# A change to a kernel

A Trainium2 kernel in raw Bass. Each change is traced through the code before it is run; then its result is given, and at the end why.

## The inputs

From the reference program:

~~~python
kernel_name = 'mk_decoder_preln_d2_seqx_r8_5e5c4a'
~~~

The reference program's inputs, by name, type and shape:

~~~text
x: float32 [4, 256, 256]
ctx_512: float32 [4, 256, 64]
L0_attn_q_w: float32 [2048, 256]
L0_attn_q_b: float32 [2048]
L0_attn_k_w: float32 [2048, 256]
L0_attn_k_b: float32 [2048]
L0_attn_v_w: float32 [2048, 256]
L0_attn_v_b: float32 [2048]
L0_attn_a_w: float32 [16, 256]
L0_attn_a_b: float32 [16]
L0_attn_b_w: float32 [16, 256]
L0_attn_b_b: float32 [16]
L0_attn_og_w: float32 [2048, 256]
L0_attn_o_w: float32 [256, 2048]
L0_attn_o_b: float32 [256]
L0_xattn_W_k: float32 [64, 64]
L0_xattn_b_k: float32 [64]
L0_xattn_ln_gamma: float32 [256]
L0_xattn_ln_beta: float32 [256]
L0_ffn_U: float32 [8, 256, 64]
L0_ffn_V: float32 [8, 64, 256]
L0_ffn_W1: float32 [256, 256]
L0_ffn_b1: float32 [256]
L0_ffn_W2: float32 [256, 8]
L0_ffn_b2: float32 [8]
L1_attn_Wqkv_w: float32 [768, 256]
L1_attn_Wqkv_b: float32 [768]
L1_attn_out_w: float32 [256, 256]
L1_attn_out_b: float32 [256]
L1_xattn_Wq: float32 [2048, 256]
L1_xattn_w_kc_q: float32 [16, 128, 192]
L1_xattn_w_kc_kv: float32 [16, 128, 64]
L1_xattn_W_qr: float32 [16, 192, 64]
L1_xattn_W_kr: float32 [16, 64, 64]
L1_xattn_Wo: float32 [256, 2048]
L1_ffn_w_gate: float32 [256, 8]
L1_ffn_w_gate_up: float32 [8, 256, 256]
L1_ffn_w_down: float32 [8, 128, 256]
L1_ffn_w_sh_gate_up: float32 [256, 1024]
L1_ffn_w_sh_down: float32 [512, 256]
~~~

## The kernel

This version passes the check below. Parts that the changes do not touch are left out, as marked.

~~~python
from contextlib import ExitStack, contextmanager
import concourse.bass as bass
from concourse import mybir
F32 = mybir.dt.float32
F32R = mybir.dt.float32r
ALU = mybir.AluOpType
ACT = mybir.ActivationFunctionType
AX_X = mybir.AxisListType.X
ds = bass.ds
P = 128
B, S, D = 4, 256, 256
T = B * S
NT = T // P
KT = D // P
TB = S // P
# ... lines 16 to 37 left out
def ln_before(s, b):
    return 2 * B + WOVEN.index((s, b)) if s in (2, 3) else B * s + b
# ... lines 40 to 123 left out
def decoder(nc, a, out):
    ctx = ExitStack()
    with ctx:
# ... lines 127 to 130 left out
        bank = [ctx.enter_context(nc.psum_tensor(f"bank{n}", [P, 512], F32)) for n in range(8)]
        X = sb("X", [P, NT, D])
        HN = sb("HN", [P, NT, D])
        HT = sb("HT", [P, KT, T])
# ... lines 135 to 137 left out
        ln_mv = sb("ln_mv", [P, NT, 2])
        ln_var = sb("ln_var", [P, NT])
        ln_r = sb("ln_r", [P, NT])
        ln_t = sb("ln_t", [P, NT])
        ln_rstd = sb("ln_rstd", [P, NT])
        ln_none = sb("ln_none", [P, 1])
        half = sb("half", [P, 2 * NT])
        big = sb("big", [P, 16384])
        work = sb("work", [P, 9216])
        o_w = sb("o_w", [P, H0, D])
        b_w = sb("b_w", [P, KT, H0])
        bb_row = sb("bb_row", [P, H0])
        ob_row = sb("ob_row", [P, D])
        mask = sb("mask", [P, P])
        beta = sb("beta", [P, NT, H0])
        bt = work[:, 7 * T:7 * T + 6 * NT * H0].rearrange("p (n c) -> p n c", n=6)
        norm = sb("norm", [P, 4, 2 * NT])
        sumsq = sb("sumsq", [P, 2, 2, NT])
        outT = big[:, :].rearrange("p (h t) -> p h t", h=H0)
        qkT = work[:, 0:2 * T].rearrange("p (n t) -> p n t", n=2)
        qk_tok = work[:, 2 * T:3 * T].rearrange("p (t c) -> p t c", t=4)
        attn = work[:, 3 * T:4 * T].rearrange("p (t i) -> p t i", t=NT)
        v_tok = work[:, 4 * T:6 * T].rearrange("p (j t d) -> p j t d", j=2, t=NT)
        gate = work[:, 6 * T:8 * T].rearrange("p (j t d) -> p j t d", j=2, t=NT)
        tanh_g = work[:, 8 * T:8 * T + 256].rearrange("p (n d) -> p n d", n=2)
        qkv_b = work[:, 8 * T + 256:9 * T].rearrange("p (j c) -> p j c", j=2)
        gated = HN[:, 0:NT // 2, :].rearrange("p (t o) d -> p t o d", t=NT // 2).rearrange("p t o (u d) -> p (t o u) d", u=2)
        w_new = HN[:, NT // 2:NT, :].rearrange("p t d -> p (t d)")
        w_first = o_w[:, 0:KT * 4 * D0 // D, :].rearrange("p h d -> p (h d)")
        sq_out = sb("sq_out", [P, 2, D0])
        PJ = bank[0:3]
        TQ = bank[3][:, :].rearrange("p (n t) -> p n t", n=2)
        SC = [b[:, :].rearrange("p (t i) -> p t i", t=4) for b in bank[4:6]]
        OV = [b[:, :].rearrange("p (t d) -> p t d", t=4) for b in bank[6:8]]
        PRB = bank[6][:, 0:NT * H0]
        ctx_tok = work[:, 3 * T:3 * T + NT * XC].rearrange("p (t c) -> p t c", t=NT)
        ctxT = work[0:XC, 2 * T:3 * T]
        wk_T = sb("wk_T", [XC, XC])
        bk_col = sb("bk_col", [XC, 1])
        bk_row = sb("bk_row", [P, XC])
        kvT = sb("kvT", [XC, T])
        kv = sb("kv", [P, NT, XC])
        cos_k = work[:, 0:2 * XC].rearrange("p (t c) -> p t c", t=TB)
        sin_k = work[:, 2 * XC:4 * XC].rearrange("p (t c) -> p t c", t=TB)
        rot_k = work[:, 4 * XC:4 * XC + NT * XC].rearrange("p (t c) -> p t c", t=NT)
        lat2 = work[:, 5 * T:6 * T].rearrange("p (t c) -> p t c", t=NT)
        lat = sb("lat", [P, NT, XC])
        latT = sb("latT", [P, T])
        x_sim = work[:, 0:1024].rearrange("p (n t j) -> p n t j", n=2, t=TB)
        x_e = work[:, 1024:2048].rearrange("p (n t j) -> p n t j", n=2, t=TB)
        x_oT = work[0:XC, 2048:2560].rearrange("p (n i) -> p n i", n=2)
        x_stat = sb("x_stat", [P, TB, 6])
        x_mv = sb("x_mv", [P, TB, 2])
        x_v = sb("x_v", [P, 4, TB])
        x_nm = sb("x_nm", [P, 2, TB])
        x_sum = sb("x_sum", [P, 2, TB])
        x_rc = sb("x_rc", [P, TB])
        XO = bank[4]
        XS = bank[5][:, :].rearrange("p (t j) -> p t j", t=TB)
        f_b1 = sb("f_b1", [P, KT])
        f_w2 = sb("f_w2", [P, KT, FK])
        f_b2 = sb("f_b2", [P, FK])
        f_h = work[:, 2560:3072].rearrange("p (m t) -> p m t", m=KT)
        f_vx = work[:, 3072:4096].rearrange("p (m t) -> p m t", m=FM)
        f_ax = work[:, 4096:5120].rearrange("p (m t) -> p m t", m=FM)
        f_aT = work[0:FK, 5120:5376]
        f_al = sb("f_al", [P, 4, TB, FK])
        f_st = sb("f_st", [P, 3, TB])
        FH = bank[0][:, :].rearrange("p (m t) -> p m t", m=KT)
        FL = bank[1][:, 0:TB * FK].rearrange("p (t k) -> p t k", t=TB)
# ... lines 208 to 214 stand in the diff
        kc_kv = big[:, 8192:8192 + H2 * XC].rearrange("p (h c) -> p h c", h=H2)
        qr_T = big[0:R2, 9216:9216 + H2 * Q2].rearrange("p (h q) -> p h q", h=H2)
        kr_T = big[0:R2, 12288:12288 + H2 * XC].rearrange("p (h c) -> p h c", h=H2)
        a_b = sb("a_b", [P, 6])
        a_bs = sb("a_bs", [P, 6])
        a_par = sb("a_par", [P, 2])
        aob_row = sb("aob_row", [P, D])
        a_q = work[:, 0:512].rearrange("p (m t) -> p m t", m=KT)
        a_k = work[:, 512:1536].rearrange("p (o m t) -> p o m t", o=2, m=KT)
        a_qn = big[:, 8192:8704].rearrange("p (m t) -> p m t", m=KT)
        a_kn = big[:, 8704:9728].rearrange("p (o m t) -> p o m t", o=2, m=KT)
        a_vT = work[:, 1536:2048].rearrange("p (m t) -> p m t", m=KT)
        a_v = work[:, 2048:2048 + TB * H1 * P].rearrange("p (l h c) -> p l h c", l=TB, h=H1)
        a_vd = [work[:, 2048 + n * HM * P:2048 + n * HM * P + HM * (P + D1)].rearrange("p (h c) -> p h c", h=HM)[:, :, 0:D1]
                for n in range(TB * KT)]
        a_p = work[:, 6272:7808].rearrange("p (n t s) -> p n t s", n=3, t=TB)
        a_cT = HN[:, TB:2 * TB, :]
        a_pT = HN[:, 2 * TB:4 * TB, :].rearrange("p (n l) t -> p n l t", n=2)
        a_nm = sb("a_nm", [P, 3, TB])
        a_sum = sb("a_sum", [P, 3, TB])
        a_rc = sb("a_rc", [P, 3, TB])
        AS = [b[:, :].rearrange("p (t s) -> p t s", t=TB) for b in (bank[2], bank[3], bank[0])]
        AT = [b[:, :].rearrange("p (l t) -> p l t", l=TB) for b in bank[4:6]]
        AC = bank[6:8]
        AB = bank[1][:, :].rearrange("p (m t) -> p m t", m=KT)
        l_q = work[:, 0:1024]
        l_rot = work[0:QH, 1024:3072].rearrange("p (o t) -> p o t", o=2)
        l_pr = work[0:QH, 3072:5120].rearrange("p (n t) -> p n t", n=4)
        l_p = work[:, 6144:7168].rearrange("p (n t l) -> p n t l", n=2, t=TB)
        l_pT = work[:, 7680:8192].rearrange("p (l t) -> p l t", l=TB)
        l_cT = big[:, 8192:16384].rearrange("p (m t) -> p m t", m=H2 // 2)
        g_now = work[0:QH, 8192:8192 + 8 * XC].rearrange("p (o j n c) -> p o j n c", o=2, j=2, n=2)
        l_nm = sb("l_nm", [P, 2, TB])
        l_sum = sb("l_sum", [P, 2, TB])
        l_rc = sb("l_rc", [P, 2, TB])
        LR = bank[2:4]
        LU = bank[4]
        LS = bank[5][:, :].rearrange("p (t l) -> p t l", t=TB)
        LT = bank[6][:, :].rearrange("p (l t) -> p l t", l=TB)
        LC = bank[7][:, :].rearrange("p (n t) -> p n t", n=2)
        e_gate = sb("e_gate", [P, KT, E6])
        e_rev = sb("e_rev", [P, E6])
        e_gu = big[:, 0:4096].rearrange("p (k e f) -> p k e f", k=KT, e=E6)
        e_sgu = big[:, 4096:6144].rearrange("p (k f) -> p k f", k=KT)
        e_dn = big[:, 6144:8192].rearrange("p (e d) -> p e d", e=E6)
        e_r = work[:, 4096:4096 + 6 * NT * E6].rearrange("p (n t e) -> p n t e", n=6, t=NT)
        e_s = sb("e_s", [P, 6, NT])
        e_comb = sb("e_comb", [P, NT, E6])
        e_th = work[:, 2048:2560].rearrange("p (n t) -> p n t", n=2)
        e_sg = work[:, 2560:3072].rearrange("p (n t) -> p n t", n=2)
        e_act = work[:, 3072:3584].rearrange("p (n t) -> p n t", n=2)
        EG = [b[:, :].rearrange("p (g t) -> p g t", g=2) for b in bank[0:2]]
        EY = [b[:, :].rearrange("p (t d) -> p t d", t=TB) for b in bank[2:4]]
        ES = bank[4:6]
        EL = bank[6][:, 0:NT * E6].rearrange("p (t e) -> p t e", t=NT)
        def passing(stack, name, shape, dt=F32):
            return stack.enter_context(nc.sbuf_tensor(name, shape, dt))
        with ExitStack() as early:
            H_hi, H_lo = passing(early, "H_hi", [P, KT, T], F32R), passing(early, "H_lo", [P, KT, T], F32R)
            W_hi, W_lo = [passing(early, n, [P, 2, KT, 4 * D0], F32R) for n in ("W_hi", "W_lo")]
        w5 = sb("w5", [P, 2, KT * K2 + Q2])
        e_sdn = sb("e_sdn", [P, SF, D])
        cos_q = sb("cos_q", [QH, 2, S])
        sin_q = sb("sin_q", [QH, 2, S])
        Gw = sb("Gw", [QH, 2, H2, XC])
        with ExitStack() as mid:
            f_wvu = passing(mid, "f_wvu", [P, 2048])
            gam_row = passing(mid, "gam_row", [P, S])
            bet_row = passing(mid, "bet_row", [P, S])
            f_w1 = passing(mid, "f_w1", [P, KT, D])
# ... lines 285 to 316 left out
        ln_tr = sem("ln_tr")
        ln_ht = sem("ln_ht")
# ... lines 319 to 357 left out
        xo_ok = sem("xo_ok")
# ... lines 359 to 365 left out
        fh_ok = sem("fh_ok")
# ... lines 367 to 377 left out
        fo_read = sem("fo_read")
# ... lines 379 to 491 left out
        def _(pool):
# ... lines 493 to 495 left out
            def ln_power(s, b, place=None):
                at = TB * b if place is None else place
                pool.wait_ge(ln_ve, ln_before(s, b) + 1)
# ... lines 499 to 540 left out
            pool.wait_ge(fo_read, B)
# ... lines 542 to 602 left out
        def _(v):
# ... lines 604 to 616 left out
            def ln_apply(s, b, place=None):
                at = TB * b if place is None else place
                two = slice(at, at + TB)
                v.wait_ge(ln_pw, ln_before(s, b) + 1)
# ... lines 621 to 735 left out
                mask_scores(H0 - 1, n)
            for n in range(2):
                gate_out(H0 - 1, 1, n, True)
            def similarity(b):
                n = b % 2
                v.wait_ge(xs_mm, b + 1)
                if b >= 2:
                    v.wait_ge(xs_exp, b - 1)
                for t in range(TB):
                    ins = nc.vector.bn_stats(x_stat[:, t, :], XS[:, t, :])
                link(ins)
                for t in range(TB):
                    ins = nc.vector.bn_aggr(x_mv[:, t, :], x_stat[:, t, :])
                link(ins)
                nc.vector.tensor_scalar(x_v[:, 0, :], x_mv[:, :, 1], X0_EPS, None, ALU.add).then_inc(xs_ve, 1)
                for t in range(TB):
                    ins = nc.vector.scalar_tensor_tensor(out=x_sim[:, n, t, :], in0=XS[:, t, :],
                                                         scalar=x_mv[:, t, 0:1], in1=gam_row[:, :],
                                                         op0=ALU.subtract, op1=ALU.mult)
                ins.then_inc(xs_free, 1)
                v.wait_ge(xs_pw, b + 1)
                link(nc.vector.scalar_tensor_tensor(out=x_v[:, 2, :], in0=x_v[:, 1, :], scalar=-0.5, in1=x_v[:, 1, :],
                                                    op0=ALU.mult, op1=ALU.mult))
                link(nc.vector.tensor_tensor(x_v[:, 2, :], x_v[:, 2, :], x_v[:, 0, :], ALU.mult))
                link(nc.vector.scalar_tensor_tensor(out=x_v[:, 3, :], in0=x_v[:, 2, :], scalar=1.5, in1=x_v[:, 1, :],
                                                    op0=ALU.add, op1=ALU.mult))
                for t in range(TB):
                    ins = nc.vector.scalar_tensor_tensor(out=x_sim[:, n, t, :], in0=x_sim[:, n, t, :],
                                                         scalar=x_v[:, 3, t:t + 1], in1=bet_row[:, :],
                                                         op0=ALU.mult, op1=ALU.add)
                link(ins)
                nc.vector.tensor_reduce(x_nm[:, n, :], x_sim[:, n], AX_X, ALU.max, negate=True).then_inc(xs_nm, 1)
            def attend_context(b):
                n = b % 2
                v.wait_ge(xs_exp, b + 1)
                link(nc.vector.reciprocal(x_rc[:, :], x_sum[:, n, :]))
                for t in range(TB):
                    ins = nc.vector.scalar_tensor_tensor(out=X[:, TB * b + t, :], in0=x_e[:, n, t, :],
                                                         scalar=x_rc[:, t:t + 1], in1=X[:, TB * b + t, :],
                                                         op0=ALU.mult, op1=ALU.add)
                link(ins)
            def mixture(b):
                wide = [P, TB, FK]
                lg, ex, al = f_al[:, 0], f_al[:, 1], f_al[:, 2]
                v.wait_ge(fl_mm, b + 1)
                link(nc.vector.tensor_tensor(lg, FL, f_b2[:, :].unsqueeze(1).broadcast_to(wide), ALU.add))
                link(nc.vector.tensor_reduce(f_st[:, 0, :], lg, AX_X, ALU.max))
                nc.vector.tensor_tensor(lg, lg, f_st[:, 0, :].unsqueeze(2).broadcast_to(wide), ALU.subtract).then_inc(fl_ex, 1)
                v.wait_ge(fl_e, b + 1)
                link(nc.vector.tensor_reduce(f_st[:, 1, :], ex, AX_X, ALU.add))
                link(nc.vector.reciprocal(f_st[:, 2, :], f_st[:, 1, :]))
                nc.vector.tensor_tensor(al, ex, f_st[:, 2, :].unsqueeze(2).broadcast_to(wide), ALU.mult).then_inc(fl_al, 1)
            def weigh(b):
                for n in range(2):
                    v.wait_ge(fa_mm, 2 * b + n + 1)
                    v.wait_ge(fx_ok, 2 * b + n + 1)
                    nc.vector.tensor_tensor(f_ax[:, 2 * n:2 * n + 2, :], f_vx[:, 2 * n:2 * n + 2, :], FA[n],
                                            ALU.mult).then_inc(fa_ok, 1)
                v.wait_ge(fo_mm, b + 1)
                nc.vector.tensor_tensor(X[:, TB * b:TB * b + TB, :], X[:, TB * b:TB * b + TB, :], FO, ALU.add).then_inc(fo_read, 1)
                v.wait_ge(fo_read, b + 1)
            v.wait_ge(x_bias, 1)
            v.wait_ge(ld_2, 32)
            for t in range(NT):
                v.wait_ge(o_mm, t + 1)
                nc.vector.tensor_tensor(X[:, t, :], X[:, t, :], bank[t % 2][:, 0:D], ALU.add).then_inc(o_read, 1)
                if t % TB == TB - 1:
                    v.wait_ge(o_read, t + 1)
                    ln_rows(1, t // TB)
                    if t // TB >= 2:
# ... lines 806 to 818 stand in the diff
                v.wait_ge(av_tr, b + 1)
                if after:
                    v.wait_ge(ac_mm, KT * b)
                for n in range(TB * KT):
                    ins = nc.vector.tensor_copy(a_vd[n], bank[1][:, n * P:n * P + P].rearrange("p (h c) -> p h c", h=HM))
                ins.then_inc(av_ok, 1)
            def next_keys(b):
                v.wait_ge(a_ok, 3 * b + 2)
                nc.vector.tensor_copy(a_k, a_kn).then_inc(a_now, 1)
            def heads(b, between, more):
                for n in range(H1 + 2):
                    if n < H1:
                        v.wait_ge(as_mm, H1 * b + n + 1)
                        nc.vector.tensor_reduce(a_nm[:, n % 3, :], AS[n % 3], AX_X, ALU.max, negate=True).then_inc(as_nm, 1)
                    if n == 0:
                        value_rows(b, between)
                    if 1 <= n <= H1:
                        v.wait_ge(as_exp, H1 * b + n)
                        nc.vector.reciprocal(a_rc[:, (n - 1) % 3, :], a_sum[:, (n - 1) % 3, :]).then_inc(as_rc, 1)
                    if n == H1 - 1 and more:
                        next_keys(b + 1)
                    if n >= 2 and n % 2:
                        v.wait_ge(at_mm, H1 * b + n - 1)
                        nc.vector.tensor_copy(a_pT[:, 1], AT[1]).then_inc(at_od, 1)
                    if n == LN_AT and between:
                        attend_self(b - 1)
                    if n == LN_AT + 1 and between:
                        ln_stats(4, b - 1, 0)
                    if n == LN_AT + 2 and between:
                        ln_apply(4, b - 1, 0)
            def attend_self(b):
                v.wait_ge(ao_mm, b + 1)
                xb = X[:, ds(TB * b, TB), :]
                link(nc.vector.tensor_tensor(xb, xb, AB, ALU.add))
                v.sem_inc(ao_read, 1)
            v.wait_ge(ld_4, 16 * 7)
            nc.vector.tensor_scalar(a_bs[:, 0:2], a_b[:, 0:2], D1 ** -0.5, None, ALU.mult)
            nc.vector.tensor_scalar(a_bs[:, 2:4], a_b[:, 2:4], a_par[:, 0:1], None, ALU.mult)
            nc.vector.tensor_scalar(a_bs[:, 4:6], a_b[:, 2:4], a_par[:, 1:2], None, ALU.mult).then_inc(consts, 1)
            v.wait_ge(x_bias, 2)
            next_keys(0)
            heads(0, False, True)
            with nc.vector.Fori(1, B - 1) as b, link.over(b, 1, B - 1, 6):
                heads(b, True, True)
            heads(B - 1, True, False)
            attend_self(B - 1)
            ln_rows(4, B - 1, 0)
            def rotate(r, part, after):
                if part == 0:
                    v.wait_ge(lb_mm, r + 1)
                    if after:
                        v.wait_ge(lb_add, r)
                products = ((0, cos_q[:, 0]), (1, sin_q[:, 0]), (1, cos_q[:, 1]), (0, sin_q[:, 1]))
                for n in (2 * part, 2 * part + 1):
                    src, table = products[n]
                    ins = nc.vector.tensor_tensor(l_pr[:, n, :].rearrange("p (b s) -> p b s", b=2),
                                                  LR[src][0:QH, :].rearrange("p (b s) -> p b s", b=2),
                                                  table.unsqueeze(1).broadcast_to([QH, 2, S]), ALU.mult)
                ins.then_inc(lb_rot, 1)
            def row_max(u, n):
                v.wait_ge(ls_mm, u + 1)
                nc.vector.tensor_reduce(l_nm[:, n % 2, :], LS, AX_X, ALU.max, negate=True).then_inc(ls_nm, 1)
            def query_lo(p, r):
                j, c = r // 2, r % 2
                upper, cols = slice(XC, 2 * XC), slice(512 * c, 512 * c + 512)
                v.wait_ge(lu_hi, 4 * p + r + 1)
                nc.vector.tensor_tensor(l_u[upper, j, cols], LU[upper, :], l_u[upper, j, cols].bitcast(F32),
                                        ALU.subtract).then_inc(lu_ok, 1)
            def row_scale(u, n):
                v.wait_ge(ls_exp, u + 1)
# ... lines 889 to 984 left out
        def _(act):
            def ln_columns(s, b, src):
                act.wait_ge(ln_tr, ln_before(s, b) + 1)
                nc.scalar.copy(HT[:, :, ds(S * b, S)], src[:, :].rearrange("p (k t) -> p k t", k=KT)).then_inc(ln_ht, 1)
# ... lines 989 to 993 left out
            for b in range(B):
# ... lines 995 to 1002 left out
                ln_columns(0, b, bank[6 + b % 2])
                act.wait_ge(ln_ht, b + 1)
# ... lines 1005 to 1026 left out
                    nc.scalar.activation(tanh_g[:, t % 2], PJ[t % 3][:, 3 * D0:4 * D0], ACT.Tanh,
                                         scale=0.5).then_inc(tanh_done, 1)
                    if t:
                        squares(h, j, t - 1, after)
                    if t in (3, 5, 7):
                        columns(h, (t - 3) // 2)
                    if after and t == 0:
                        columns(h - 1, 3)
                    if more and t == 1:
                        weights_hi(h + 1, 1 - j, after)
                    if after > 1 and t == 4:
                        head_out(h - 2)
                squares(h, j, NT - 1, after)
            head_columns(0, 0, 0, True)
            for n in range(2):
                act.wait_ge(lat_mm, n + 1)
                nc.scalar.copy(latT[:, 512 * n:512 * n + 512], bank[4 + n][:, :]).then_inc(latT_ok, 1)
            z, m, u, w, lw, c = [bt[:, n, :] for n in range(6)]
            act.wait_ge(bt_abs, 1)
            nc.scalar.activation(u, c, ACT.Exp, scale=-1.0).then_inc(bt_exp, 1)
            act.wait_ge(bt_w, 1)
            nc.scalar.activation(lw, w, ACT.Ln).then_inc(bt_ln, 1)
            head_columns(1, 1, 1, True)
            with nc.scalar.Fori(1, H0 // 2 - 1) as i:
                for j in range(2):
                    head_columns(2 * i + j, j, 2, True)
            head_columns(H0 - 2, 0, 2, True)
            head_columns(H0 - 1, 1, 2, False)
            columns(H0 - 1, 3)
            head_out(H0 - 2)
            head_out(H0 - 1)
            def context_out(b):
                act.wait_ge(xo_mm, b + 1)
                nc.scalar.activation(x_oT[:, b % 2, :], XO[0:XC, 0:S], ACT.Copy, scale=X0_SCALE).then_inc(xo_ok, 1)
            def context_exp(b):
                n = b % 2
                act.wait_ge(xs_nm, b + 1)
                for t in range(TB):
                    ins = nc.scalar.activation(x_e[:, n, t, :], x_sim[:, n, t, :], ACT.Exp, bias=x_nm[:, n, t:t + 1],
                                               accum_out=x_sum[:, n, t:t + 1])
                ins.then_inc(xs_exp, 1)
            def hidden(b):
                act.wait_ge(fh_mm, b + 1)
                for m in range(KT):
                    ins = nc.scalar.activation(f_h[:, m, :], FH[:, m, :], ACT.Relu, bias=f_b1[:, m:m + 1])
                ins.then_inc(fh_ok, 1)
                for n in range(2):
                    act.wait_ge(fx_mm, 2 * b + n + 1)
                    nc.scalar.copy(f_vx[:, 2 * n:2 * n + 2, :], FX[n]).then_inc(fx_ok, 1)
            def mixture_exp(b):
                act.wait_ge(fl_ex, b + 1)
                nc.scalar.activation(f_al[:, 1], f_al[:, 0], ACT.Exp).then_inc(fl_e, 1)
                act.wait_ge(fa_tr, b + 1)
                nc.scalar.copy(f_aT, FT).then_inc(fa_T, 1)
            def keep_G(n):
                act.wait_ge(wp_mm, 2 * n + 1)
                nc.scalar.copy(Gw[:, n // 2, 8 * (n % 2):8 * (n % 2) + 8, :], WP[0:QH, :].rearrange("p (h c) -> p h c", h=8)).then_inc(wp_ok, 1)
            def keep_M(n):
                act.wait_ge(wp_mm, 2 * n + 2)
                nc.scalar.copy(Mw[:, 2 * n:2 * n + 2, :], WP[:, :].rearrange("p (m d) -> p m d", m=2)).then_inc(wp_ok, 1)
            for b in range(B):
                ln_columns(1, b, bank[6 + b % 2])
                if b in (1, 2):
                    context_out(b - 1)
                if b >= 2:
                    context_exp(b - 2)
            for n in range(1, B + 2):
                if n + 1 < B:
                    context_out(n + 1)
                if n >= 2:
# ... lines 1097 to 1111 stand in the diff
                if kind == 0:
                    if after:
                        act.wait_ge(a_now, 2 * b)
                    for m in range(KT):
                        ins = nc.scalar.activation(a_qn[:, m, :], AB[:, m, :], ACT.Identity, bias=a_bs[:, m:m + 1],
                                                   scale=D1 ** -0.5)
                elif kind == 1:
                    for o in range(2):
                        for m in range(KT):
                            ins = nc.scalar.activation(a_kn[:, o, m, :], AB[:, m, :], ACT.Identity,
                                                       bias=a_bs[:, 2 + 2 * o + m:3 + 2 * o + m], scale=a_par[:, o:o + 1])
                else:
                    for m in range(KT):
                        ins = nc.scalar.activation(a_vT[:, m, :], AB[:, m, :], ACT.Identity, bias=a_b[:, 4 + m:5 + m])
                ins.then_inc(a_ok, 1)
            def next_queries(b):
                act.wait_ge(a_ok, 3 * b + 1)
                nc.scalar.copy(a_q, a_qn).then_inc(a_now, 1)
            def context_columns(b, m):
                act.wait_ge(ac_mm, KT * b + m + 1)
                nc.scalar.copy(a_cT[:, m, :], AC[m][:, 0:S]).then_inc(ac_T, 1)
            def head_exps(b, between, more):
                for n in range(H1 + 2):
                    if n == 0 and between:
                        context_columns(b - 1, 1)
                    if more and n in NEXT_AT[0:3]:
                        next_columns(b + 1, NEXT_AT.index(n), True)
                    if n < H1:
                        act.wait_ge(as_nm, H1 * b + n + 1)
                        for t in range(TB):
                            ins = nc.scalar.activation(a_p[:, n % 3, t, :], AS[n % 3][:, t, :], ACT.Exp,
                                                       bias=a_nm[:, n % 3, t:t + 1], accum_out=a_sum[:, n % 3, t:t + 1])
                        ins.then_inc(as_exp, 1)
                    if n == H1 - 1 and more:
                        next_queries(b + 1)
                    if n >= 2 and n % 2 == 0:
                        act.wait_ge(at_mm, H1 * b + n - 1)
                        nc.scalar.copy(a_pT[:, 0], AT[0]).then_inc(at_ev, 1)
                    if n == HM + 3:
                        context_columns(b, 0)
                    if n == LN_AT + 3 and between:
                        ln_columns(4, b - 1, bank[1])
            act.wait_ge(consts, 3)
            for kind in range(3):
                next_columns(0, kind, False)
            next_queries(0)
            head_exps(0, False, True)
            with nc.scalar.Fori(1, B - 1) as b:
                head_exps(b, True, True)
            head_exps(B - 1, True, False)
            context_columns(B - 1, 1)
            ln_columns(4, B - 1, bank[1])
            def query_keys(p, q, c):
                act.wait_ge(l_q_mm, 4 * p + q + 1)
                nc.scalar.copy(l_q[:, 512 * c:512 * c + 512], bank[c][:, :]).then_inc(l_q_ok, 1)
            def query_latents(p, r, use):
                j, c = r // 2, r % 2
                act.wait_ge(lu_mm, 4 * p + r + 1)
                if use:
                    act.wait_ge(ls_mm, 8 * p - 8 + 2 * (2 * c + 1) + j + 1)
                nc.scalar.copy(l_u[:, j, 512 * c:512 * c + 512], LU[:, :]).then_inc(lu_hi, 1)
            def attended(p, u, n):
                b = n // 2
                act.wait_ge(lv_mm, u + 1)
                nc.scalar.copy(l_cT[:, ds(p - 1, 1), b * S:b * S + S].rearrange("p o t -> p (o t)"), LC[:, b % 2, :]).then_inc(lc_ok, 1)
            def unit_exp(u, n):
                act.wait_ge(ls_nm, u + 1)
                for t in range(TB):
                    ins = nc.scalar.activation(l_p[:, n % 2, t, :], LS[:, t, :], ACT.Exp, bias=l_nm[:, n % 2, t:t + 1],
                                               accum_out=l_sum[:, n % 2, t:t + 1])
# ... lines 1182 to 1211 left out
            for b in range(B):
                ln_columns(5, b, bank[6 + b % 2])
                act.wait_ge(ln_ht, 5 * B + b + 1)
# ... lines 1215 to 1235 left out
        def _(pe):
            mm = nc.tensor.matmul
            def ln_turn(s, b, dst, place=None, behind=1):
                if s or b >= 2:
                    pe.wait_ge(ln_ht, ln_before(s, b) - behind)
                pe.wait_ge(ln_h, ln_before(s, b) + 1)
                for t in range(TB):
                    for k in range(KT):
                        ins = nc.tensor.transpose(dst[:, k * S + t * P:k * S + t * P + P],
                                                  HN[:, (TB * b if place is None else place) + t, k * P:k * P + P],
                                                  ident[:, :])
                ins.then_inc(ln_tr, 1)
            pe.wait_ge(ld_c, 16)
            for b in range(B):
                ln_turn(0, b, bank[6 + b % 2])
# ... lines 1251 to 1259 left out
            pe.wait_ge(ln_ht, B)
# ... lines 1261 to 1305 left out
                ins.then_inc(tr_mm, 1)
            def head(h, j, after):
                for t in range(NT):
                    project_tile(h, j, t, after)
                    if after:
                        if t == 0:
                            turn_queries(h - 1, 3, after)
                        if t == 1:
                            scores(h - 1, after > 1)
                        if t in (5, 6):
                            values(h - 1, 1 - j, t - 5, after > 1)
                        if t in (2, 3) and after > 1:
                            turn_head(h - 2, t - 2)
                    if t in (2, 4, 6):
                        turn_queries(h, t // 2 - 1, after)
            pe.wait_ge(consts, 1)
            head(0, 0, 0)
            pe.wait_ge(lat_ok, 1)
            for t in range(NT):
                ins = nc.tensor.transpose(bank[4 + t // 4][:, t % 4 * P:t % 4 * P + P], lat2[:, t, :], ident[:, :])
                if t % 4 == 3:
                    ins.then_inc(lat_mm, 1)
            pe.wait_ge(ld_1, 16 * 4)
            for t in range(NT):
                for k in range(KT):
                    ins = mm(PRB[:, t * H0:t * H0 + H0], HT[:, k, t * P:t * P + P], b_w[:, k, :],
                             start=(k == 0), stop=(k == KT - 1))
            ins.then_inc(bt_mm, 1)
            head(1, 1, 1)
            with nc.tensor.Fori(1, H0 // 2) as i:
                for j in range(2):
                    head(2 * i + j, j, 2)
            turn_queries(H0 - 1, 3, True)
            scores(H0 - 1, True)
            for n in range(2):
                turn_head(H0 - 2, n)
            for n in range(2):
                values(H0 - 1, 1, n, True)
            for n in range(2):
                turn_head(H0 - 1, n)
            def context_product(b):
                pe.wait_ge(ln_ht, B + b + 1)
                if b:
                    pe.wait_ge(xo_ok, b)
                for k in range(KT):
                    ins = mm(XO[0:XC, 0:S], kv[:, TB * b + k, :], HT[:, k, b * S:b * S + S],
                             start=(k == 0), stop=(k == KT - 1))
                ins.then_inc(xo_mm, 1)
            def context_similarity(b):
                pe.wait_ge(xo_ok, b + 1)
                if b:
                    pe.wait_ge(xs_free, b)
                for t in range(TB):
                    ins = mm(XS[:, t, :], x_oT[:, b % 2, t * P:t * P + P], kvT[:, b * S:b * S + S],
                             start=True, stop=True)
                ins.then_inc(xs_mm, 1)
            pe.wait_ge(pj_read, NT * H0)
            pe.wait_ge(ld_o, 16)
            pe.wait_ge(outT_ok, 2 * H0)
            for t in range(NT):
                if t >= 2:
                    pe.wait_ge(o_read, t - 1)
                for h in range(H0):
                    ins = mm(bank[t % 2][:, 0:D], outT[:, h, t * P:t * P + P], o_w[:, h, :],
                             start=(h == 0), stop=(h == H0 - 1))
                ins.then_inc(o_mm, 1)
                if t % TB == 0 and t:
                    ln_turn(1, t // TB - 1, bank[6 + (t // TB - 1) % 2])
                    if t // TB >= 2:
                        context_product(t // TB - 2)
                        context_similarity(t // TB - 2)
# ... lines 1377 to 1383 stand in the diff
                                 start=(k == 0), stop=(k == KT - 1))
                ins.then_inc(fh_mm, 1)
            def ffn_ranks(b, n):
                if b:
                    pe.wait_ge(fa_ok, 2 * b - 1 + n)
                for m in range(2):
                    for k in range(KT):
                        ins = mm(FX[n][:, m, :], f_v[:, k, (2 * n + m) * P:(2 * n + m + 1) * P], HT[:, k, b * S:b * S + S],
                                 start=(k == 0), stop=(k == KT - 1))
                ins.then_inc(fx_mm, 1)
            def ffn_logits(b):
                pe.wait_ge(fh_ok, b + 1)
                if b:
                    pe.wait_ge(fa_T, b)
                for t in range(TB):
                    for k in range(KT):
                        ins = mm(FL[:, t, :], f_h[:, k, t * P:t * P + P], f_w2[:, k, :], start=(k == 0), stop=(k == KT - 1))
                ins.then_inc(fl_mm, 1)
            def ffn_alpha(b):
                pe.wait_ge(fl_al, b + 1)
                for t in range(TB):
                    ins = nc.tensor.transpose(FT[:, t * P:t * P + P], f_al[:, 2, t, :], ident[:, :])
                ins.then_inc(fa_tr, 1)
            def ffn_spread(b):
                pe.wait_ge(fa_T, b + 1)
                pe.wait_ge(fx_ok, 2 * b + 2)
                for m in range(FM):
                    ins = mm(FA[m // 2][:, m % 2, :], f_sel[:, m, :], f_aT, start=True, stop=True)
                    if m % 2:
# ... lines 1413 to 1418 stand in the diff
                ins.then_inc(fo_mm, 1)
            def product_G(n):
                if n:
                    pe.wait_ge(wp_ok, 2 * n)
                for h in range(8 * (n % 2), 8 * (n % 2) + 8):
                    ins = mm(WP[0:QH, (h % 8) * XC:(h % 8 + 1) * XC], qr_T[:, h, n // 2 * QH:n // 2 * QH + QH], kr_T[:, h, :],
                             start=True, stop=True)
                ins.then_inc(wp_mm, 1)
            def product_M(n):
                pe.wait_ge(wp_ok, 2 * n + 1)
                for m in range(2 * n, 2 * n + 2):
                    for j in range(2):
                        ins = mm(WP[j * XC:j * XC + XC, (m % 2) * D:(m % 2) * D + D], kc_kv[:, 2 * m + j, :], wo_T[:, 2 * m + j, :],
                                 start=True, stop=True)
                ins.then_inc(wp_mm, 1)
            pe.wait_ge(ln_ht, 2 * B)
            pe.wait_ge(o_read, NT)
            pe.wait_ge(ld_3, 16 * 7)
            for n in range(1, B + 2):
                b = n - 2
                if n + 1 < B:
                    context_product(n + 1)
                    context_similarity(n + 1)
                if b >= 0:
                    ffn_hidden(b)
                    ffn_ranks(b, 0)
                    ffn_logits(b)
# ... lines 1446 to 1453 stand in the diff
                    pe.wait_ge(ld_p, 16 * 4)
                if n <= B:
                    product_G(n - 1)
# ... lines 1457 to 1462 stand in the diff
            ln_turn(3, B - 1, bank[7], behind=0)
            def project(b, kind):
                if kind:
                    pe.wait_ge(a_ok, 3 * b + kind)
                if kind < 3:
                    for m in range(KT):
                        for k in range(KT):
                            ins = mm(AB[:, m, :], a_w[:, k, kind * D + m * P:kind * D + m * P + P], HT[:, k, ds(b * S, S)],
                                     start=(k == 0), stop=(k == KT - 1))
                    ins.then_inc(a_mm, 1)
                else:
                    for t in range(TB):
                        for m in range(KT):
                            ins = nc.tensor.transpose(bank[1][:, t * D + m * P:t * D + m * P + P], a_vT[:, m, t * P:t * P + P], ident[:, :])
                    ins.then_inc(av_tr, 1)
            def attend(b, between, more):
                pe.wait_ge(a_now, 2 * b + 2)
                for n in range(H1 + 3):
                    if more and n in NEXT_AT:
                        if n == NEXT_AT[0]:
                            pe.wait_ge(av_ok, b + 1)
                            pe.wait_ge(ln_ht, 4 * B + b)
                        project(b + 1, NEXT_AT.index(n))
                    if n < H1:
                        m, g, o = n // 8, n % 8 // 2, n % 2
                        rows = slice(32 * g, 32 * g + 32)
                        if n >= 3:
                            pe.wait_ge(as_exp, H1 * b + n - 2)
                        for t in range(TB):
                            ins = mm(AS[n % 3][:, t, :], a_q[rows, m, t * P:t * P + P], a_k[rows, o, m, :], start=True, stop=True)
                        ins.then_inc(as_mm, 1)
                    if between and n == 2:
                        pe.wait_ge(av_ok, b + 1)
                        project_out(b - 1)
                    if 2 <= n < H1 + 2:
                        q = n - 2
                        pe.wait_ge(ap_ok, H1 * b + q + 1)
                        if q >= 2:
                            (pe.wait_ge(at_ev, H1 // 2 * b + q // 2) if q % 2 == 0 else pe.wait_ge(at_od, H1 // 2 * b + q // 2))
                        for l in range(TB):
                            for t in range(TB):
                                ins = nc.tensor.transpose(AT[q % 2][:, l, t * P:t * P + P], a_p[:, q % 3, t, l * P:l * P + P], ident[:, :])
                        ins.then_inc(at_mm, 1)
                    if n >= 3:
                        q = n - 3
                        (pe.wait_ge(at_ev, H1 // 2 * b + q // 2 + 1) if q % 2 == 0 else pe.wait_ge(at_od, H1 // 2 * b + q // 2 + 1))
                        if q == 0:
                            pe.wait_ge(av_ok, b + 1)
                        for l in range(TB):
                            ins = mm(AC[q // HM][:, 0:S], a_v[:, l, q, :], a_pT[:, q % 2, l, :],
                                     start=(q % HM == 0 and l == 0), stop=(q % HM == HM - 1 and l == TB - 1))
                        if q % HM == HM - 1:
                            ins.then_inc(ac_mm, 1)
                    if n == LN_AT + 3 and between:
                        pe.wait_ge(ao_read, b)
                        ln_turn(4, b - 1, bank[1], 0, 0)
            def project_out(b):
                pe.wait_ge(ac_T, KT * b + KT)
                for t in range(TB):
                    for c in range(KT):
                        ins = mm(AB[:, t, :], a_cT[:, c, t * P:t * P + P], a_ow[:, c, :], start=(c == 0), stop=(c == KT - 1))
                ins.then_inc(ao_mm, 1)
            pe.wait_ge(wp_ok, 8)
            pe.wait_ge(ld_4, 16 * 7)
            pe.wait_ge(consts, 3)
            for kind in range(4):
                project(0, kind)
            attend(0, False, True)
            with nc.tensor.Fori(1, B - 1) as b:
                attend(b, True, True)
# ... lines 1533 to 1535 left out
            ln_turn(4, B - 1, bank[1], 0, 0)
# ... lines 1537 to 1628 left out
            pe.wait_ge(ln_ht, 5 * B)
# ... lines 1630 to 1637 left out
            for t in range(NT):
# ... lines 1639 to 1643 left out
                if t >= 3 and t % 2:
                    b = t // 2 - 1
                    ln_turn(5, b, bank[6 + b % 2])
            expert_up(0, 0, False)
            expert_up(0, 1, False)
            ln_turn(5, 3, bank[7])
# ... lines 1650 to 1672 left out
            pe.wait_ge(ln_ht, 6 * B)
# ... lines 1674 to 1697 left out
~~~

## The check

Each version is built for the chip and then run in the instruction-level simulator with its race detector on. The run must end, and the outputs must be finite and agree with the reference within bounds. A version can fail by a data race, a semaphore race, a deadlock, NaN or inf, wrong values, a read of memory that it has not written, or a refusal by the build. The simulator fills memory that was never written with NaN and refuses most reads of bytes that still belong to an earlier tile.

## Change 1, to the kernel above

~~~diff
--- before.py
+++ after.py
@@ -208,7 +208,7 @@
         FT = bank[1][0:FK, 0:S]
         FA = [b[:, :].rearrange("p (m t) -> p m t", m=2) for b in bank[2:4]]
         FX = FA
-        FO = bank[0][:, :].rearrange("p (t d) -> p t d", t=TB)
+        FO = bank[4][:, :].rearrange("p (t d) -> p t d", t=TB)
         wo_T = o_w[:, :, :]
         Mw = o_w[:, 0:H2 // 2, :]
         WP = bank[6]
@@ -806,13 +806,14 @@
                         similarity(t // TB - 2)
             v.wait_ge(ld_3, 16 * 7)
             for n in range(1, B + 2):
+                if n >= 2:
+                    mixture(n - 2)
                 if n <= B:
                     attend_context(n - 1)
                     ln_rows(2, n - 1)
                 if n + 1 < B:
                     similarity(n + 1)
                 if n >= 2:
-                    mixture(n - 2)
                     weigh(n - 2)
                     ln_rows(3, n - 2)
             def value_rows(b, after):
@@ -1097,15 +1098,14 @@
                     hidden(n - 2)
                 if n >= 3:
                     ln_columns(3, n - 3, bank[7])
-                if n <= B:
-                    ln_columns(2, n - 1, bank[7])
-                if n + 1 < B:
-                    context_exp(n + 1)
                 if n >= 2:
                     mixture_exp(n - 2)
                 if n <= B:
                     keep_G(n - 1)
+                    ln_columns(2, n - 1, bank[7])
                     keep_M(n - 1)
+                if n + 1 < B:
+                    context_exp(n + 1)
             ln_columns(3, B - 1, bank[7])
             def next_columns(b, kind, after):
                 act.wait_ge(a_mm, 3 * b + kind + 1)
@@ -1377,7 +1377,7 @@
             ln_turn(1, B - 1, bank[7])
             def ffn_hidden(b):
                 if b:
-                    pe.wait_ge(fo_read, b)
+                    pe.wait_ge(fh_ok, b)
                 for m in range(KT):
                     for k in range(KT):
                         ins = mm(FH[:, m, :], f_w1[:, k, m * P:m * P + P], HT[:, k, b * S:b * S + S],
@@ -1413,6 +1413,10 @@
                         ins.then_inc(fa_mm, 1)
             def ffn_out(b):
                 pe.wait_ge(fa_ok, 2 * b + 2)
+                if b:
+                    pe.wait_ge(fo_read, b)
+                else:
+                    pe.wait_ge(xo_ok, B)
                 for t in range(TB):
                     for m in range(FM):
                         ins = mm(FO[:, t, :], f_ax[:, m, t * P:t * P + P], f_u[:, m, :], start=(m == 0), stop=(m == FM - 1))
@@ -1446,8 +1450,6 @@
                     ffn_ranks(b, 1)
                 if b >= 1:
                     ln_turn(3, b - 1, bank[7], behind=0)
-                if n <= B:
-                    ln_turn(2, n - 1, bank[7], behind=0)
                 if b >= 0:
                     ffn_alpha(b)
                 if n == 1:
@@ -1457,6 +1459,7 @@
                 if b >= 0:
                     ffn_spread(b)
                 if n <= B:
+                    ln_turn(2, n - 1, bank[7], behind=0)
                     product_M(n - 1)
                 if b >= 0:
                     ffn_out(b)
~~~

### Trace

1. Hunks in order.
 - `FO` moves from `bank[0]` to `bank[4]`, which is also `XO`.
 - DVE: `mixture(n - 2)` moves ahead of `attend_context(n - 1)`.
 - ACT: `ln_columns(2, n - 1)` moves from before `keep_G` to between `keep_G` and `keep_M`; `context_exp(n + 1)` goes last.
 - PE: `ffn_hidden` waits `fh_ok >= b` instead of `fo_read >= b`.
 - PE: `ffn_out` gains `fo_read >= b`, or `xo_ok >= B` at b = 0.
 - PE: `ln_turn(2, n - 1)` (bank 7, `ln_tr`) moves to after `ffn_spread`, before `product_M`.

2. Does `FO` in bank 4 collide with `XO`? `ffn_out(0)` waits `xo_ok >= 4`. `context_out` runs for 0, 1, then 2 (n=1) and 3 (n=2), so four increments exist and every ACT read of `XO` is complete. For b = 1..3, `fo_read >= b` orders the DVE read of the old `FO`. Bank 4 is safe here.

3. Does bank 0 stay safe? It holds only `FH` now. `ffn_hidden(1)` overwrites what `hidden(0)` read with Relu, whose last activation gives `fh_ok` = 1. As a guard for `FH`, the new wait is enough.

4. Do the LayerNorm turns keep one order? PE turns: (2,0); (2,1); (3,0),(2,2); (3,1),(2,3); (3,2); (3,3). ACT columns follow the same order, and DVE rows give (2,0); (2,1),(3,0); (2,2),(3,1) and so on. The `WOVEN` list is left out, but this sequence is the same before and after. In bank 7, `behind=0` makes each turn wait for the previous column copy.

5. Deadlock at n=1? PE: product and similarity 2, `product_G(0)`, `ln_turn(2,0)`, `product_M(0)`. ACT: `context_out(2)`, `keep_G(0)`, `ln_columns(2,0)`, `keep_M(0)`, `context_exp(2)`. DVE: `attend_context(0)`, rows (2,0), `similarity(2)`. Each wait names something earlier on its peer.
 At n=2, DVE `mixture(0)` needs `fl_mm` 1 and `fl_e` 1; ACT reaches `mixture_exp(0)` right after `hidden(0)`; PE reaches `ffn_alpha(0)` without needing row (2,1). Then PE `product_G(1)` needs `wp_ok` 2 from `keep_M(0)`, already passed. At n=3, `ln_turn(3,0)` needs `ln_rows(3,0)`, issued at the end of DVE trip 2. At n=5 only the FFN part remains, with (3,2), then (3,3). No cycle shows in the printed lines.

6. Who orders `HT` before `ffn_hidden(b)` reads `HT[:, k, b * S:b * S + S]`? The writer is `ln_columns(2, b)`, counted in `ln_ht`. `ln_turn(2, b)` waits only for `ln_ht >= ln_before(2, b)`, the copy before it, and `ffn_hidden` has no `ln_ht` wait. Formerly ACT issued `ln_columns(2, n - 1)` and then `keep_G(n - 1)`, while `product_M(n - 1)` waits `wp_ok >= 2(n-1) + 1`, so `keep_G`'s increment covered the copy. The Trainium skill, on the tensor engine, calls the ACT queue strict FIFO. Now `keep_G` stands before the copy and that cover is gone.

7. b = 0 in trip n=2: `context_similarity(3)` waits `xo_ok >= 4`, incremented by `context_out(3)`, later in ACT's queue than `ln_columns(2,0)`. Another wait supplies the order here.

8. b = 1 in trip n=3: there is no `context_similarity`, since n+1 = 4. `ffn_hidden(1)` waits `fh_ok >= 1`, from `hidden(0)`, ahead of `ln_columns(2,1)` on ACT. PE waits since `ln_turn(2,1)`: `product_M(1)` needs `wp_ok` 3, from `keep_G(1)`, also ahead of it; `ffn_out(0)` needs `fa_ok` 2 and `xo_ok` 4.

9. Could `fa_ok` 2 carry the order through DVE? Before it, DVE passed `fl_e` 1, `xs_exp` 2, `xs_mm` 4, `xs_pw` 4, `fa_mm` 2 and `fx_ok` 2. The ACT ones come from `mixture_exp(0)`, `context_exp(1)` and `hidden(0)`, all ahead of `ln_columns(2,1)`. The row (2,1) statistics precede the transpose, so they cannot follow its copy. The removed `fo_read >= 1` would not cover it either.

10. So `ffn_hidden(1)` reads `HT` columns 256..511 unordered with the ACT copy writing them. At b = 2, PE has passed `wp_ok` 5, which is `keep_G(2)`, ahead of `ln_columns(2,2)`; `fh_ok` 2 is earlier still. The gap repeats there, and b = 3 has the same shape. `ln_turn(3, b - 1)` waits `ln_ht` only after the hidden and rank products were issued.

11. Weighing: the bank 4 move and the wait graph hold, so a hang is unlikely. The unordered `HT` read exists on every schedule as a missing edge, even if timing often lets the copy land first. Stale values would be a consequence; the race detector is expected to report first, at `ffn_hidden(1)` against `ln_columns(2,1)`.

Verdict before the run: it fails with a data race (chance of passing: 7 in 100).

### Result

The version failed with a data race.

~~~text
RaceCondition: Single-core race (core 0)
READ(HT) without proper synchronization with prior op WRITE(HT) which is Activation instruction #535, but this READ is only synchronized with Activation instructions through #534.
Prior Instruction I-3315 : ACT TensorCopy wait:S[ln_tr]>=10 out=[dt.float32@HT_set+256:[[2048, 128], [1024, 2], [1, 256]]] in=[dt.float32@bank7_set:[[512, 128], [1, 512]]]  update:S[ln_ht]++1
Current Instruction I-4990 :  PE Matmult wait:S[fh_ok]>=1 out=[dt.float32@bank0_set:[[512, 128], [1, 256]]] in=[dt.float32@HT_set+256:[[2048, 128], [1, 256]], dt.float32@f_w1_set:[[512, 128], [1, 128]]] start_tensor_calc=True stop_tensor_calc=False tile_size=(128, 128) tile_position=(0, 0) 
~~~

## Trying a fix

Steps 6 to 10 found it. ACT `I-3315`, waiting `ln_tr>=10`, is `ln_columns(2, 1)`; PE `I-4990`, behind `fh_ok>=1`, is `ffn_hidden(1)`, reading `HT` from offset 256. PE is synchronized only through Activation #534, one short of the copy's #535. A direct `ln_ht` wait is missing.

~~~diff
--- before.py
+++ after.py
@@ -1379,4 +1379,5 @@
                 if b:
                     pe.wait_ge(fh_ok, b)
+                pe.wait_ge(ln_ht, ln_before(2, b) + 1)
                 for m in range(KT):
                     for k in range(KT):
~~~

The count `ln_before(2, b) + 1` names the copy of row (2, b), so hidden and rank products follow it for every b. ACT issues that copy one trip earlier and its transpose precedes the wait on PE, so no cycle arises. `FX` and `f_vx` remain guarded by `fa_ok`, bank 4 by `fo_read` and `xo_ok`. The risk left is a second missing edge formerly supplied by the early `fo_read` wait. Chance of passing: 90 in 100.

The patched version passed the check.

The patched version passed, which confirms the missing `ln_ht` edge; it was not run on a chip. The patch cures the fault: the wait also stands ahead of `ffn_ranks`, which reads the same columns, and it keeps every hunk of the change. At b = 0 it adds nothing, since `xo_ok >= 4` already gave the order. PE can no longer start the hidden product before the copy has landed. No run tested a hunk alone.

## Why change 1 failed

The deciding rule comes from the overview page of the Trainium skill: engines run in parallel and only semaphores order them. That page calls unsynchronised access to the same memory a real hazard, so a chip could read old or half-written `HT`; how often that would happen was not measured. Before the change, the copy stood ahead of `keep_G` on ACT, so `product_M`'s wait on `wp_ok` covered it.

The trace in hindsight. The forecast of a data race was right. Steps 6 and 8 decided it. Step 7 holds too: b = 0 is ordered by another wait, so b = 1 is the first exposed read.

Step 4 leaned on the left-out `WOVEN`, and so does the patch's count `ln_before(2, b) + 1`; the message's count for the copy agrees with (2,1) at index 1. The patched version keeps the bank 4 move and the new ACT and PE order and passes, so with the added wait the checker found no collision, race or deadlock in what steps 2 to 5 examine. The gaps at b = 2 and 3 in step 10 are not in the failing run's message; the patch's wait covers them too.

To carry over. When a copy moves past another instruction on its engine, find every consumer on other engines that relied on that instruction's semaphore to cover the copy, and trace a later trip as well, since at b = 0 here an unrelated wait supplied the order.
